# A change to a kernel

A Trainium2 kernel in raw Bass. Each change is traced through the code before it is run; then its result is given, and at the end why.

## The inputs

From the reference program:

~~~python
kernel_name = 'mk_conv_attn_hybrid_d4_conv_nhwc1024_r4_eb88f5'
~~~

The reference program's inputs, by name, type and shape:

~~~text
x: float32 [8, 16, 32, 256]
L0_conv_Wt: float32 [128, 256]
L0_conv_Wp: float32 [128, 256]
L0_conv_Wg: float32 [128, 256]
L0_conv_Ww: float32 [256, 128]
L0_conv_gamma: float32 [256]
L0_conv_beta: float32 [256]
L1_conv_Wt: float32 [128, 256]
L1_conv_Wp: float32 [128, 256]
L1_conv_Wg: float32 [128, 256]
L1_conv_Ww: float32 [256, 128]
L1_conv_gamma: float32 [256]
L1_conv_beta: float32 [256]
L2_attn_W_qkv: float32 [256, 384]
L2_attn_W_o: float32 [256, 256]
L2_ffn_proj_w: float32 [8, 256]
L2_ffn_proj_b: float32 [8]
L2_ffn_expert_bias: float32 [8]
L2_ffn_fc1_w: float32 [8, 512, 256]
L2_ffn_fc1_b: float32 [8, 512]
L2_ffn_fc2_w: float32 [8, 256, 512]
L2_ffn_fc2_b: float32 [8, 256]
L2_ffn_sh1_w: float32 [1024, 256]
L2_ffn_sh1_b: float32 [1024]
L2_ffn_sh2_w: float32 [256, 1024]
L2_ffn_sh2_b: float32 [256]
L3_attn_Wq: float32 [256, 256]
L3_attn_Wk: float32 [64, 256]
L3_attn_Wv: float32 [64, 256]
L3_attn_Wo: float32 [256, 256]
L3_attn_Wkc: float32 [4, 16]
L3_attn_Wg_slc: float32 [16, 256]
L3_attn_Wg_swa: float32 [16, 256]
L3_ffn_w1: float32 [8, 256, 1024]
L3_ffn_b1: float32 [8, 1024]
L3_ffn_w2: float32 [8, 1024, 256]
L3_ffn_b2: float32 [8, 256]
L3_ffn_gate_w: float32 [256, 8]
L3_ffn_gate_b: float32 [8]
L3_ffn_expert_biases: float32 [8]
~~~

## The kernel

This version passes the check below. Parts that the changes do not touch are left out, as marked.

~~~python
from contextlib import ExitStack
import numpy as np
import concourse.bass as bass
from concourse import mybir
F32 = mybir.dt.float32
F32R = mybir.dt.float32r
BF16 = mybir.dt.bfloat16
I32 = mybir.dt.int32
U32 = mybir.dt.uint32
ALU = mybir.AluOpType
ACT = mybir.ActivationFunctionType
AX = mybir.AxisListType
ds = bass.ds
P = 128
B, T, N, C = 8, 16, 32, 256
LAT = C // 2
S = T * N
TOK = B * S
KC = C // P
NT = TOK // P
TB = S // P
NH, NKV, HD = 16, 4, 16
GR = NH // NKV
# ... lines 24 to 28 left out
ROWS3 = 2 * P
SLOT_TILES = {2: E * ROOM, 3: EXPERT_TILES * ROWS3 // P}
DUMMY_ROWS = {2: ROOM * P, 3: 2 * P}
# ... lines 32 to 42 stand in the diff
    emb = np.concatenate([freqs, freqs], axis=-1)
    width_of = (np.arange(P) % 32 // GR, np.arange(P) % (HD // 2))
# ... lines 45 to 51 stand in the diff
        "c_expert": np.ascontiguousarray(np.broadcast_to(np.arange(E, dtype=np.float32), (P, E))),
        "c_tilestart": np.ascontiguousarray(np.broadcast_to(
            np.arange(EXPERT_TILES, dtype=np.float32) * ROWS3, (P, EXPERT_TILES))),
        "c_dummy2": (TOK + np.arange(P)[:, None] + np.arange(SLOT_TILES[2])[None, :] % ROOM * P).astype(np.float32),
        "c_dummy3": (TOK + np.arange(P)[:, None] + np.arange(SLOT_TILES[3])[None, :] % 2 * P).astype(np.float32),
        "c_bits": np.ascontiguousarray(np.broadcast_to(
# ... lines 58 to 69 left out
class Net:
    def __init__(self, nc, ctx, dram):
        self.nc, self.ctx, self.dram = nc, ctx, dram
        self.part, self.sems = 0, []
# ... lines 74 to 76 left out
        self.stats = self.sb("x_stats", [P, NT, 6], F32)
        self.xT = None
    def hold_channels(self, tag, ctx):
        self.xT = self.sb(f"{tag}_x_channels", [P, KC, TOK], F32, ctx)
    def go_on(self, engine):
        engine.sem_inc(self.going, 1)
    def sb(self, name, shape, dt, ctx=None):
        return (ctx or self.ctx).enter_context(self.nc.sbuf_tensor(name, shape, dt))
    def ps(self, name, shape, dt, ctx):
        return ctx.enter_context(self.nc.psum_tensor(name, shape, dt))
    def sem(self, name):
        semaphore = self.nc.alloc_semaphore(name=name)
        self.sems.append(semaphore)
        return semaphore
    def clear_semaphores(self):
# ... lines 92 to 95 left out
        self.going = self.sem(f"going{self.part}")
class Ahead:
    def __init__(self, net, name, ctx):
        self.net, self.name, self.ctx, self.pairs = net, name, ctx, []
        self.loaded = net.sem(f"{name}_loaded")
    def tile(self, name, shape, source=None, dt=F32):
        tile = self.net.sb(f"{self.name}_{name}", shape, dt, self.ctx)
        if source is not None:
            self.load(tile[:], source)
        return tile
# ... lines 106 to 110 left out
    def wait(self, engine):
        engine.wait_ge(self.loaded, 16 * len(self.pairs))
def load_tokens(net, ahead):
    nc = net.nc
    with ExitStack() as ctx:
        ring = [net.sb(f"load_ring{p}", [P, TB, C], F32, ctx) for p in range(2)]
        turned = net.ps("load_turned", [P, 2, KC, S], F32, ctx)
# ... lines 118 to 123 left out
        with nc.Block() as block:
            @block.sync
            def _(sp):
                sp.dma_start(net.ident[:, :], net.dram["c_ident"]).then_inc(const_in, 16)
                def load(b, p):
                    sp.dma_start(ring[p][:, :, :], x_tiles[:, ds(b * TB, TB), :]).then_inc(loaded[p], 16)
# ... lines 130 to 157 left out
            def _(act):
                with act.Fori(0, B // 2) as i:
                    for p in range(2):
                        act.wait_ge(turned_ready, i * 2 + p + 1)
                        act.activation(net.xT[:, 0, ds((i * 2 + p) * S, S)], turned[:, p, 0, :],
                                       ACT.Copy).then_inc(copied_a, 1)
            @block.vector
            def _(dve):
                with dve.Fori(0, B // 2) as i:
                    for p in range(2):
                        dve.wait_ge(turned_ready, i * 2 + p + 1)
                        dve.tensor_copy(net.xT[:, 1, ds((i * 2 + p) * S, S)],
                                        turned[:, p, 1, :]).then_inc(copied_v, 1)
# ... lines 171 to 183 left out
def token_stats(net, dve, b, done):
    for t in range(TB):
        dve.bn_stats(net.stats[:, ds(b * TB + t, 1), :], net.x[:, ds(b * TB + t, 1), :]).then_inc(done, 1)
def conv_weights(net, layer, ctx):
    ahead = Ahead(net, f"L{layer}_conv_weights", ctx)
    dram = net.dram
    ahead.w_in = ahead.tile("w_in", [P, 3, C])
# ... lines 191 to 197 stand in the diff
            ahead.load(ahead.affine[:, j, c:c + 1],
                       dram[f"L{layer}_conv_{w}"][c * P:(c + 1) * P].rearrange("(p a) -> p a", a=1))
    return ahead
# ... lines 201 to 246 stand in the diff
        sqrt_asked, sqrt_done = sem("sqrt_asked"), sem("sqrt_done")
        norm_step = sem("norm_step")
        norm_ready = sem("norm_ready")
        bn_done_a, bn_done_v = sem("bn_done_a"), sem("bn_done_v")
# ... lines 251 to 263 stand in the diff
                for j in range(3):
                    for k in range(KC):
                        bank, at = ((ps_s[:, 0, :], 2 * j + k) if 2 * j + k < 4 else (ps_s[:, 1, :], 2 * j + k - 4))
                        pe.transpose(bank[:, at * P:(at + 1) * P], w_in[:, j, k * P:(k + 1) * P], net.ident[:, :])
# ... lines 268 to 270 left out
                pe.wait_ge(w_ready, 2)
                def product(out, left, right, first=True, last=True):
                    (left_high, left_low), (right_high, right_low) = left, right
                    pe.matmul(out, left_low, right_high, start=first, stop=False)
                    pe.matmul(out, left_high, right_high, start=False, stop=False)
                    return pe.matmul(out, left_high, right_low, start=False, stop=last)
# ... lines 277 to 344 stand in the diff
                                                    normed[p][:, c, t * P:(t + 1) * P], net.ident[:, :])
                        last.then_inc(bn_turned, 1)
                    turn(0, 0, True)
                    turn(1, 1, True)
                    with pe.Fori(1, B // 2) as i:
                        for p in range(2):
# ... lines 351 to 393 stand in the diff
                if not to_tokens:
                    act.activation(net.xT[:, 0, :], net.xT[:, 0, :], ACT.Identity, bias=shift[:, 0:1],
                                   scale=scale[:, 0:1]).then_inc(bn_done_a, 1)
                else:
                    def norm0(b, p, first):
                        if not first:
                            act.wait_ge(bn_turned, b - 1)
                        act.activation(normed[p][:, 0, :], net.xT[:, 0, ds(b * S, S)], ACT.Identity,
# ... lines 402 to 408 stand in the diff
                    with act.Fori(1, B // 2) as i:
                        for p in range(2):
                            take(i * 2 + p - 2, p)
# ... lines 412 to 507 stand in the diff
                    s.did(dve.bn_aggr(mv[:, c, :], stats[:, c, :, :].rearrange("p b f -> p (b f)")))
                s.wait()
# ... lines 510 to 517 left out
                dve.tensor_tensor(shift, affine[:, 1, :], tmp, ALU.subtract).then_inc(norm_ready, 1)
                dve.wait_ge(norm_ready, 1)
                if not to_tokens:
                    dve.tensor_scalar(net.xT[:, 1, :], net.xT[:, 1, :], scale[:, 1:2], shift[:, 1:2],
                                      ALU.mult, ALU.add).then_inc(bn_done_v, 1)
                else:
                    def norm1(b, p, first):
                        if not first:
                            dve.wait_ge(bn_turned, b - 1)
                        dve.tensor_scalar(normed[p][:, 1, :], net.xT[:, 1, ds(b * S, S)], scale[:, 1:2], shift[:, 1:2],
                                          ALU.mult, ALU.add).then_inc(bn_done_v, 1)
# ... lines 529 to 542 left out
        first, second = conv_weights(net, 0, ctx), conv_weights(net, 1, ctx)
        load_tokens(net, first)
        conv_block(net, 0, False, first, ahead=second)
        conv_block(net, 1, True, second)
def layer_norm(net, tag, ahead, to_dram=None):
    nc = net.nc
    with ExitStack() as ctx:
        sb = lambda name, shape, dt=F32: net.sb(f"{tag}_{name}", shape, dt, ctx)
        sem = lambda name: net.sem(f"{tag}_{name}")
        mv = sb("mv", [P, NT, 2])
        var, root, rstd, tmp = (sb(n, [P, NT]) for n in ("var", "root", "rstd", "tmp"))
        normed = [sb(f"normed{p}", [P, TB, C]) for p in range(2)]
        turned = net.ps(f"{tag}_turned", [P, 2, KC, S], F32, ctx)
# ... lines 556 to 559 left out
        copied = sem("copied")
        stored = [sem(f"stored{p}") for p in range(2)]
        with nc.Block() as block:
            @block.vector
            def _(dve):
                for t in range(NT):
                    dve.bn_aggr(mv[:, t, :], net.stats[:, t, :]).then_inc(aggr_step, 1)
# ... lines 567 to 587 left out
            def _(pe):
                def turn(b, p, first):
                    pe.wait_ge(normed_ready, b + 1)
                    if not first:
                        pe.wait_ge(copied, b - 1)
# ... lines 593 to 603 left out
            def _(act):
                act.wait_ge(sqrt_asked, 1)
                act.activation(root[:, :], root[:, :], ACT.Sqrt).then_inc(sqrt_done, 1)
                with act.Fori(0, B // 2) as i:
                    for p in range(2):
                        act.wait_ge(turned_ready, i * 2 + p + 1)
                        act.activation(net.xT[:, :, ds((i * 2 + p) * S, S)], turned[:, p, :, :],
                                       ACT.Copy).then_inc(copied, 1)
# ... lines 612 to 624 left out
def qkv_weights(net, layer, ctx):
    ahead = Ahead(net, f"L{layer}_qkv_weights", ctx)
    dram = net.dram
    if layer == 2:
        ahead.plain = ahead.tile("plain", [P, KC, 3 * P], dram["L2_attn_W_qkv"].rearrange("(k p) n -> p k n", p=P))
    else:
        ahead.w_in = ahead.tile("w_in", [P, 3, C])
# ... lines 632 to 634 left out
        ahead.wg_in = ahead.tile("wg_in", [32, C])
        ahead.load(ahead.wg_in[0:16, :], dram["L3_attn_Wg_slc"])
        ahead.load(ahead.wg_in[16:32, :], dram["L3_attn_Wg_swa"])
        ahead.rope = ahead.tile("rope", [P, 4, S], dram["c_rope"])
    return ahead
def project_plain(net, weights, ahead, scratch, values):
    nc = net.nc
    tag = "L2_qkv"
    KV = NKV * HD
    PAIRS = B // 2
    with ExitStack() as ctx:
        sb = lambda name, shape, dt=F32: net.sb(f"{tag}_{name}", shape, dt, ctx)
        sem = lambda name: net.sem(f"{tag}_{name}")
# ... lines 648 to 657 left out
        w_ready = sem("w_ready")
        q_ready, q_high, q_rested, q_middle, q_low = (sem(f"q_{n}") for n in ("ready", "high", "rested", "middle", "low"))
        k_ready, k_high, k_rested, k_middle, k_low = (sem(f"k_{n}") for n in ("ready", "high", "rested", "middle", "low"))
# ... lines 661 to 663 left out
        with nc.Block() as block:
            @block.sync
            def _(sp):
# ... lines 667 to 673 left out
                def store_k(i):
                    sp.wait_ge(k_low, i + 1)
                    for u in range(2):
                        at = (2 * i + u) * KV
# ... lines 678 to 787 left out
def project_rotary(net, weights, ahead, scratch, values, gates):
    nc = net.nc
    tag = "L3_qkv"
    KV = NKV * HD
# ... lines 792 to 794 left out
    with ExitStack() as ctx:
        sb = lambda name, shape, dt=F32: net.sb(f"{tag}_{name}", shape, dt, ctx)
        sem = lambda name: net.sem(f"{tag}_{name}")
# ... lines 798 to 809 left out
        w_in, wg_in, rope = weights.w_in, weights.wg_in, weights.rope
        w_turned, w_ready = sem("w_turned"), sem("w_ready")
        ready, vg_ready, vg_copied, vg_turned = (sem(n) for n in ("ready", "vg_ready", "vg_copied", "vg_turned"))
        k_ready = sem("k_ready")
        cosines, sined, rotated, high, rested, middle, low = (
# ... lines 815 to 826 left out
        with nc.Block() as block:
            @block.sync
            def _(sp):
                ahead.start(sp)
                for n, o in enumerate(order):
                    sp.wait_ge(low, n + 1)
                    src = parts[n % 3]
                    if isinstance(o, str):
                        at = 4 * int(o[1]) * KV
# ... lines 836 to 931 left out
            def _(dve):
# ... lines 933 to 943 left out
                def rotate(n):
                    o = order[n]
                    at = 2 if isinstance(o, str) else 0
# ... lines 947 to 1005 left out
def attention(net, layer, weights, scratch, values, gates, out):
# ... lines 1007 to 1014 left out
    with ExitStack() as ctx:
        sb = lambda name, shape, dt=F32: net.sb(f"{tag}_{name}", shape, dt, ctx)
        sem = lambda name: net.sem(f"{tag}_{name}")
# ... lines 1018 to 1050 left out
        with nc.Block() as block:
# ... lines 1052 to 1113 left out
            def _(pe):
# ... lines 1115 to 1148 left out
                def weigh_values(u, j, kb, first):
# ... lines 1150 to 1155 left out
                    for r in range(GR):
                        src = {0: pr[:, r, :], 1: pr[:, GR + r, 0:3 * P],
# ... lines 1158 to 1229 left out
            def _(dve):
# ... lines 1231 to 1254 left out
                def split_tops(u, j, first):
# ... lines 1256 to 1258 left out
                    rows, src = top_rows[j % 2], ps_top[0:GR * TB, 0:P]
# ... lines 1260 to 1305 left out
    ahead = Ahead(net, f"L{layer}_out_weights", ctx)
    source = net.dram["L2_attn_W_o" if layer == 2 else "L3_attn_Wo"]
    ahead.w_in = ahead.tile("w_in", [P, KC, C], source.rearrange("(k p) c -> p k c", p=P))
    ahead.causal = ahead.tile("causal", [P, P], net.dram["c_causal"])
# ... lines 1310 to 1314 left out
        sb = lambda name, shape, dt=F32: net.sb(f"{tag}_{name}", shape, dt, ctx)
        sem = lambda name: net.sem(f"{tag}_{name}")
        w_in = weights.w_in
# ... lines 1318 to 1320 left out
        turned = net.ps(f"{tag}_turned", [P, KC, S], F32, ctx)
        w_ps = net.ps(f"{tag}_w_ps", [P, KC, C], F32, ctx)
        proj = [net.ps(f"{tag}_proj{p}", [P, TB, C], F32, ctx) for p in range(2)]
        w_turned, w_ready = sem("w_turned"), sem("w_ready")
        rows_ready = sem("rows_ready")
        turned_ready = sem("turned_ready")
        copied = sem("copied")
        projected = sem("projected")
        added = sem("added")
        stats_step = sem("stats_step")
# ... lines 1331 to 1350 left out
                def project(b, p, first):
                    pe.wait_ge(copied, b + 1)
                    if not first:
                        pe.wait_ge(added, b - 1)
                    for t in range(TB):
                        for k in range(KC):
                            last = pe.matmul(proj[p][:, t, :], rowsT[p][:, k, t * P:(t + 1) * P], w[:, k, :],
                                             start=k == 0, stop=k == KC - 1)
                    last.then_inc(projected, 1)
# ... lines 1360 to 1433 left out
    ahead = Ahead(net, f"L{layer}_route_constants", ctx)
    dram = net.dram
    ahead.room = ahead.tile("room", [P, C])
    if layer == 2:
        ahead.w_in = ahead.room[0:E, :]
        ahead.load(ahead.w_in, dram["L2_ffn_proj_w"])
        ahead.bits = ahead.tile("bits", [P, BITS, E], dram["c_bits"], I32)
        bias, expert_bias = dram["L2_ffn_proj_b"], dram["L2_ffn_expert_bias"]
    else:
        ahead.w_in = ahead.room[:, 0:KC * E].rearrange("p (k e) -> p k e", k=KC)
        ahead.load(ahead.w_in, dram["L3_ffn_gate_w"].rearrange("(k p) e -> p k e", p=P))
        bias, expert_bias = dram["L3_ffn_gate_b"], dram["L3_ffn_expert_biases"]
    ahead.bias_z = ahead.tile("bias_z", [P, E], bias.partition_broadcast(P))
    ahead.bias_row = ahead.tile("bias_row", [P, E], expert_bias.partition_broadcast(P))
    ahead.before = ahead.tile("before", [P, P], dram["c_before"])
    ahead.expert_no = ahead.tile("expert_no", [P, E], dram["c_expert"])
    if layer == 3:
        ahead.tile_start = ahead.tile("tile_start", [P, EXPERT_TILES], dram["c_tilestart"])
    ahead.dummy = ahead.tile("dummy", [P, SLOT_TILES[layer]], dram[f"c_dummy{layer}"])
    ahead.lane = ahead.tile("lane", [P, P], dram["c_lane"])
    return ahead
def route(net, layer, constants, tables, early_loads=(), shared=None):
# ... lines 1456 to 1459 left out
        sb = lambda name, shape, dt=F32: net.sb(f"{tag}_{name}", shape, dt, ctx)
        sem = lambda name: net.sem(f"{tag}_{name}")
# ... lines 1462 to 1480 left out
        w_in, bias_z, bias_row, before = constants.w_in, constants.bias_z, constants.bias_row, constants.before
        expert_no, lane, dummy = constants.expert_no, constants.lane, constants.dummy
        z, sig, key, first, second, chosen, tmp, weights = (
            late(n, by_tile) for n in ("z", "sig", "key", "first", "second", "chosen", "tmp", "weights"))
# ... lines 1485 to 1488 left out
        high, low = sb("high", [P, 2, NT]), sb("low", [P, 2, NT])
# ... lines 1490 to 1508 left out
        ps_out = net.ps(f"{tag}_ps_out", [P, 2, 2, S], F32, ctx)
# ... lines 1510 to 1515 left out
        w_turned, w_ready = sem("w_turned"), sem("w_ready")
# ... lines 1517 to 1531 left out
            def _(sp):
                for to, source in early_loads:
                    with nc.allow_non_contiguous_dma(reason="bias columns"):
                        sp.dma_start(to, source).then_inc(early_loaded, 16)
                if shared is not None:
                    shared.load(sp)
                if early_loads:
                    sp.wait_ge(early_loaded, len(early_loads) * 16)
# ... lines 1540 to 1612 left out
            def _(act):
                for h in range(2):
                    act.wait_ge(z_ready, h + 1)
                    act.activation(z_rows[h], ps_wide[:, h, :], ACT.Copy).then_inc(z_copied, 1)
                act.wait_ge(z_in, 1)
                act.activation(sig[:, :, :], z[:, :, :], ACT.Exp, scale=-1.0).then_inc(exp_done, 1)
                if shared is not None:
                    shared.activate(act)
# ... lines 1621 to 1890 left out
        self.net = net
        sb = lambda name, shape, dt=F32: net.sb(f"L2_shared_{name}", shape, dt, ctx)
        sem = lambda name: net.sem(f"L2_shared_{name}")
        def pair(name, shape):
            return tuple(sb(f"{name}_{part}", shape, F32R) for part in ("high", "low"))
# ... lines 1896 to 1904 left out
        self.full = [sb(f"full{j}", [P, S]) for j in range(self.RING)]
# ... lines 1906 to 1912 left out
        self.w_in = [sem(f"w_in{h}") for h in range(2)]
        self.turned, self.w_high, self.w_low = sem("turned"), sem("w_high"), sem("w_low")
# ... lines 1915 to 1922 left out
        dram, net = self.net.dram, self.net
# ... lines 1924 to 1928 left out
        with net.nc.allow_non_contiguous_dma(reason="bias columns"):
# ... lines 1930 to 1957 left out
    def product(self, pe, out, left, right, first, last):
        (left_high, left_low), (right_high, right_low) = left, right
        pe.matmul(out, left_low, right_high, start=first, stop=False)
        pe.matmul(out, left_high, right_high, start=False, stop=False)
        return pe.matmul(out, left_high, right_low, start=False, stop=last)
# ... lines 1963 to 1998 left out
        for g, ((high, low), full) in enumerate(self.weight_groups()):
# ... lines 2000 to 2016 left out
        high, low = self.x_parts[b % 2]
# ... lines 2018 to 2023 left out
        for g, ((high, low), full) in enumerate(self.weight_groups()):
# ... lines 2025 to 2028 left out
        row = self.b2_row[:, :].unsqueeze(1).to_broadcast([P, 2, C])
# ... lines 2030 to 2034 left out
    def add(self, dve, b):
        x_b = self.net.x[:, b * TB:(b + 1) * TB, :].rearrange("p (u t) c -> p u (t c)", u=2)
        dve.wait_ge(self.h_used, (b + 1) * self.SH)
        dve.tensor_tensor(x_b, self.out[:, b % 2, :, :], x_b, ALU.add).then_inc(self.added, 1)
# ... lines 2039 to 2055 left out
        self.net = net
        sb = lambda name, shape, dt=F32: net.sb(f"L3_staged_{name}", shape, dt, ctx)
# ... lines 2058 to 2063 left out
        net = self.net
# ... lines 2065 to 2069 left out
def staged_experts(net, rows, total, tables, staged):
    nc = net.nc
    tag = "L3_experts"
    FC = FF3 // P
    CH = 2
    W = CH * P
# ... lines 2076 to 2080 left out
        sb = lambda name, shape, dt=F32: net.sb(f"{tag}_{name}", shape, dt, ctx)
        sem = lambda name: net.sem(f"{tag}_{name}")
        def pair(name, shape):
            return tuple(sb(f"{name}_{part}", shape, F32R) for part in ("high", "low"))
# ... lines 2085 to 2087 left out
        xT = [pair(f"xT{j}", [P, KC, W]) for j in range(2)]
        full = sb("full", [P, FC, W])
# ... lines 2090 to 2107 left out
            def _(sp):
                for i in range(1, NS):
                    e = expert_of(sp, i)
                    if i >= 2:
                        sp.wait_ge(w1_low, KC * (i - 1))
                    sp.dma_start(staged.w1[i % 2][:, :, :], staged.w1_in[:, ds(e, 1)].rearrange("p a k f -> p (a k) f")
                                 ).then_inc(w1_in[i % 2], 16)
                    if i >= 2:
                        sp.wait_ge(w2_low, KC * (i - 1))
                    sp.dma_start(staged.w2[i % 2][:, :, :], staged.w2_in[:, ds(e, 1)].rearrange("p a j c -> p (a j) c")
                                 ).then_inc(w2_in[i % 2], 16)
# ... lines 2119 to 2147 left out
                def product(out, left, right, first, last):
                    (left_high, left_low), (right_high, right_low) = left, right
                    pe.matmul(out, left_low, right_high, start=first, stop=False)
                    pe.matmul(out, left_high, right_high, start=False, stop=False)
                    return pe.matmul(out, left_high, right_low, start=False, stop=last)
                def cut(parts, *at):
                    return tuple(part[at] for part in parts)
# ... lines 2155 to 2217 left out
                def split_x(i):
                    act.wait_ge(x_turned, i + 1)
                    if i >= 2:
                        act.wait_ge(h_ready, FC * (i - 1))
                    act.activation(xT[i % 2][0][:, :, :], ps_x[:, :, :], ACT.Copy).then_inc(x_high, 1)
# ... lines 2223 to 2266 left out
                def split_x(i):
                    high, low = xT[i % 2]
                    dve.wait_ge(x_high, i + 1)
                    dve.tensor_tensor(low[:, :, :], ps_x[:, :, :], high[:, :, :].bitcast(F32), ALU.subtract
                                      ).then_inc(x_low, 1)
# ... lines 2272 to 2308 left out
def roomy_experts(net, rows, total, tables):
    nc = net.nc
    tag = "L2_experts"
    FF, FC = 512, 4
    TILES = E * ROOM
    CH = 2
    W = CH * P
# ... lines 2316 to 2320 left out
        sb = lambda name, shape, dt=F32: net.sb(f"{tag}_{name}", shape, dt, ctx)
# ... lines 2322 to 2409 left out
                def product(out, left, right, first, last):
                    (left_high, left_low), (right_high, right_low) = left, right
                    pe.matmul(out, left_low, right_high, start=first, stop=False)
                    pe.matmul(out, left_high, right_high, start=False, stop=False)
                    return pe.matmul(out, left_high, right_low, start=False, stop=last)
                def cut(parts, *at):
                    return tuple(part[at] for part in parts)
# ... lines 2417 to 2482 left out
                def split_x(i):
                    act.wait_ge(x_turned, i + 1)
                    if i >= 2:
                        act.wait_ge(h_ready, FC * (i - 1))
                    act.activation(xT[i % 2][0][:, :, :], ps_x[:, :, :], ACT.Copy).then_inc(x_high, 1)
# ... lines 2488 to 2524 left out
                def split_x(i):
                    high, low = xT[i % 2]
                    dve.wait_ge(x_high, i + 1)
                    dve.tensor_tensor(low[:, :, :], ps_x[:, :, :], high[:, :, :].bitcast(F32), ALU.subtract
                                      ).then_inc(x_low, 1)
# ... lines 2530 to 2568 left out
        def _(sp):
            for b in range(B):
                sp.dma_start(net.x[:, b * TB:(b + 1) * TB, :],
                             total[b * S:(b + 1) * S, :].rearrange("(u p) c -> p u c", p=P)).then_inc(loaded[b], 16)
            for b in range(B):
                sp.wait_ge(loaded[b], 16)
        @block.vector
        def _(dve):
            for b in range(B):
                dve.wait_ge(loaded[b], 16)
                token_stats(net, dve, b, stats_step)
def ffn_block(net, layer, total):
    tag = f"L{layer}_moe"
    rows = net.nc.dram_tensor(f"{tag}_rows", (TOK, C), F32).ap()
# ... lines 2583 to 2610 left out
def kernel(**inputs):
# ... lines 2612 to 2616 left out
    dram = {k: nc.dram_tensor(k, v.shape, mybir.dt.from_np(v.dtype), kind="ExternalInput").ap()
# ... lines 2618 to 2623 left out
~~~

## The check

Each version is built for the chip and then run in the instruction-level simulator with its race detector on. The run must end, and the outputs must be finite and agree with the reference within bounds. A version can fail by a data race, a semaphore race, a deadlock, NaN or inf, wrong values, a read of memory that it has not written, or a refusal by the build. The simulator fills memory that was never written with NaN and refuses most reads of bytes that still belong to an earlier tile.

## Change 1, to the kernel above

~~~diff
--- before.py
+++ after.py
@@ -32,11 +32,10 @@
 BN_EPS = 1e-5
 LN_EPS = 1e-5
 def host_constants():
-    tok = np.arange(S)
-    same_time = tok[:, None] // N == tok[None, :] // N
-    same_joint = tok[:, None] % N == tok[None, :] % N
-    mix = (same_time / np.float32(N) + same_joint / np.float32(T)) / np.float32(T + N)
-    mix = mix.astype(np.float32).reshape(TB, P, S).transpose(1, 0, 2)
+    lane = np.arange(P)
+    same_time = lane[:, None] // N == lane[None, :] // N
+    same_joint = lane[:, None] % (P // T) == lane[None, :] % (P // T)
+    mask = np.stack([same_time / np.float32(N), same_joint / np.float32(T)], 1) / np.float32(T + N)
     q, k = np.arange(P)[:, None], np.arange(P)[None, :]
     inv = np.float32(1.0) / np.float32(10000.0) ** (np.arange(0, HD, 2, dtype=np.float32) / np.float32(HD))
     freqs = np.arange(S, dtype=np.float32)[:, None] * inv.astype(np.float32)
@@ -45,7 +44,7 @@
     rope = np.stack([f(emb).T[w] for w in width_of for f in (np.cos, np.sin)], 1)
     return {
         "c_ident": np.eye(P, dtype=np.float32),
-        "c_mix": np.ascontiguousarray(mix),
+        "c_mask": np.ascontiguousarray(mask.astype(np.float32)),
         "c_causal": np.where(k > q, np.float32(-1e30), np.float32(0)).astype(np.float32),
         "c_rope": np.ascontiguousarray(rope.astype(np.float32)),
         "c_before": (q < k).astype(np.float32),
@@ -191,7 +190,7 @@
     for j, w in enumerate(("Wt", "Wp", "Wg")):
         ahead.load(ahead.w_in[:, j, :], dram[f"L{layer}_conv_{w}"])
     ahead.ww_in = ahead.tile("ww_in", [P, KC, LAT], dram[f"L{layer}_conv_Ww"].rearrange("(k p) l -> p k l", p=P))
-    ahead.mix = ahead.tile("mix", [P, TB, S], dram["c_mix"])
+    ahead.mask = ahead.tile("mask", [P, 2, P], dram["c_mask"])
     ahead.affine = ahead.tile("affine", [P, 2, KC])
     for j, w in enumerate(("gamma", "beta")):
         for c in range(KC):
@@ -201,46 +200,48 @@
 def conv_block(net, layer, to_tokens, weights, ahead=None):
     nc = net.nc
     n_ = f"L{layer}"
+    JT = P // T
+    g_rows = nc.dram_tensor(f"{n_}_g_rows", (2, S, LAT), F32).ap()
     with ExitStack() as ctx:
         sb = lambda name, shape, dt=F32: net.sb(f"{n_}_{name}", shape, dt, ctx)
         sem = lambda name: net.sem(f"{n_}_{name}")
-        w_in, ww_in, mix, affine = weights.w_in, weights.ww_in, weights.mix, weights.affine
-        wT = [sb(f"wT_{part}", [P, KC, 3, LAT], F32R) for part in ("high", "low")]
+        w_in, ww_in, mask, affine = weights.w_in, weights.ww_in, weights.mask, weights.affine
+        wT = [sb(f"wT_{part}", [P, KC, 2, LAT], F32R) for part in ("high", "low")]
+        wgT = sb("wgT", [P, KC, LAT])
         wwT = [sb(f"wwT_{part}", [P, C], F32R) for part in ("high", "low")]
+        def ring(name, shape):
+            return [sb(f"{name}{p}", shape) for p in range(2)]
         def parts_of(name, shape):
             return [tuple(sb(f"{name}_{part}{p}", shape, F32R) for part in ("high", "low")) for p in range(2)]
-        xb_parts = parts_of("xb", [P, KC, S])
-        normed = [sb(f"normed{p}", [P, KC, S]) for p in range(2)] if to_tokens else None
-        theta, phi, g = parts_of("theta", [P, S]), parts_of("phi", [P, S]), parts_of("g", [P, TB, LAT])
-        mixed_full = [sb(f"mixed_full{p}", [P, TB, S]) for p in range(2)]
-        mixed = parts_of("mixed", [P, TB, S])
+        xb = parts_of("xb", [P, KC, S])
         st = parts_of("st", [P, S])
+        normed = ring("normed", [P, KC, S]) if to_tokens else None
+        theta, phi, st_full = ring("theta", [P, S]), ring("phi", [P, S]), ring("st_full", [P, S])
+        phi_joint = ring("phi_joint", [P, S])
+        g = [ring("g_by_time", [P, TB, LAT]), ring("g_by_joint", [P, TB, LAT])]
+        mixed = [ring("mixed_time", [P, TB, P]), ring("mixed_joint", [P, TB, P])]
         stats = sb("stats", [P, KC, B, 6])
         norm = sb("norm", [P, 12, KC])
         mv = sb("mv", [P, KC, 2])
-        turned = net.ps(f"{n_}_ps_turned", [P, S], F32, ctx)
+        ps_theta = net.ps(f"{n_}_ps_theta", [P, S], F32, ctx)
         ps_phi = net.ps(f"{n_}_ps_phi", [P, S], F32, ctx)
         ps_g = net.ps(f"{n_}_ps_g", [P, TB, LAT], F32, ctx)
         ps_s = net.ps(f"{n_}_ps_s", [P, 2, S], F32, ctx)
-        ps_st = net.ps(f"{n_}_ps_st", [P, S], F32, ctx)
-        ps_out = net.ps(f"{n_}_ps_out", [P, KC, S], F32, ctx)
-        ps_theta = turned
+        ps_st = net.ps(f"{n_}_ps_st", [P, 2, S], F32, ctx)
+        ps_out0 = net.ps(f"{n_}_ps_out", [P, S], F32, ctx)
+        ps_out = [ps_out0[:, :], ps_st[:, 1, :]]
         w_turned = sem("w_turned")
         w_ready = sem("w_ready")
         w_high = sem("w_high")
-        xb_ready = sem("xb_ready")
-        xb_low = sem("xb_low")
-        projected = sem("projected")
-        proj_copied = sem("proj_copied")
-        proj_low = sem("proj_low")
-        scored = sem("scored")
-        masked = sem("masked")
-        mixed_high = sem("mixed_high")
-        mixed_low_p = sem("mixed_low_p")
-        mixed_low_v = sem("mixed_low_v")
-        st_ready = sem("st_ready")
+        xb_high, xb_low = sem("xb_high"), sem("xb_low")
+        theta_ready, phi_ready, g_ready = sem("theta_ready"), sem("phi_ready"), sem("g_ready")
+        theta_copied, phi_copied, g_copied = sem("theta_copied"), sem("phi_copied"), sem("g_copied")
+        g_stored, g_turned = [sem(f"g_stored{p}") for p in range(2)], [sem(f"g_turned{p}") for p in range(2)]
+        scored = [sem("scored_time"), sem("scored_joint")]
+        masked = [sem("masked_time"), sem("masked_joint")]
+        st_ready = [sem("st_ready_time"), sem("st_ready_joint")]
         st_copied = sem("st_copied")
-        st_low = sem("st_low")
+        st_summed, st_high, st_low = sem("st_summed"), sem("st_high"), sem("st_low")
         out_ready = sem("out_ready")
         out_added = sem("out_added")
         stats_step = sem("stats_step")
@@ -251,13 +252,26 @@
         bn_turned = sem("bn_turned")
         bn_copied = sem("bn_copied")
         stats_done = sem("stats_done")
-        LOW_P = 2
         mean, var, root, inv, scale, shift, tmp = (norm[:, j, :] for j in range(7))
+        def by_joint(row):
+            return row.rearrange("p (i u j) -> p u i j", u=TB, j=JT)
         with nc.Block() as block:
             @block.sync
             def _(sp):
                 if ahead is not None:
                     ahead.start(sp)
+                for b in range(B):
+                    p, n = b % 2, b // 2 + 1
+                    sp.wait_ge(g_copied, b + 1)
+                    if b >= 2:
+                        sp.wait_ge(g_turned[p], 16 * TB * (n - 1))
+                    sp.dma_start(g_rows[p].rearrange("(t p) l -> p t l", p=P), g[0][p][:, :, :]).then_inc(g_stored[p], 16)
+                    sp.wait_ge(g_stored[p], 16 * n)
+                    if b >= 2:
+                        sp.wait_ge(st_ready[1], b - 1)
+                    for u in range(TB):
+                        sp.dma_start(g[1][p][:, u, :], g_rows[p].rearrange("(i u j) l -> u i j l", u=TB, j=JT)[u]
+                                     ).then_inc(g_turned[p], 16)
             @block.tensor
             def _(pe):
                 weights.wait(pe)
@@ -277,68 +291,77 @@
                 def cut(parts, *at):
                     return tuple(part[at] for part in parts)
                 every = slice(None)
-                def project(b, p, first):
-                    pe.wait_ge(xb_ready, b + 1)
+                def project(b):
+                    p = b % 2
+                    pe.wait_ge(xb_high, b + 1)
                     pe.wait_ge(xb_low, b + 1)
-                    for j, out in enumerate((ps_theta, ps_phi)):
-                        if not first:
-                            pe.wait_ge(proj_low, b * 3 + j - 2)
+                    for j, (out, copied, ready) in enumerate(((ps_theta, theta_copied, theta_ready),
+                                                              (ps_phi, phi_copied, phi_ready))):
+                        if b:
+                            pe.wait_ge(copied, b * (j + 1))
                         for k in range(KC):
-                            last = product(out[:, :], cut(wT, every, k, j, every), cut(xb_parts[p], every, k, every),
+                            last = product(out[:, :], cut(wT, every, k, j, every), cut(xb[p], every, k, every),
                                            k == 0, k == KC - 1)
-                        last.then_inc(projected, 1)
-                    if not first:
-                        pe.wait_ge(proj_low, b * 3)
+                        last.then_inc(ready, 1)
+                def make_g(b):
+                    if b:
+                        pe.wait_ge(g_copied, b)
                     for t in range(TB):
+                        at = slice(b * S + t * P, b * S + (t + 1) * P)
                         for k in range(KC):
-                            last = product(ps_g[:, t, :], cut(xb_parts[p], every, k, slice(t * P, (t + 1) * P)),
-                                           cut(wT, every, k, 2, every), k == 0, k == KC - 1)
-                    last.then_inc(projected, 1)
-                def score(b, p, first):
-                    pe.wait_ge(proj_low, b * 3 + 2)
-                    for kb in range(TB):
-                        if not (first and kb < 2):
-                            pe.wait_ge(masked, b * TB + kb - 1)
-                        product(ps_s[:, kb % 2, :], cut(phi[p], every, slice(kb * P, (kb + 1) * P)),
-                                cut(theta[p], every, every)).then_inc(scored, 1)
-                def weigh(b, p, first):
-                    pe.wait_ge(proj_low, b * 3 + 3)
-                    pe.wait_ge(mixed_low_p, b + 1)
-                    pe.wait_ge(mixed_low_v, b + 1)
-                    if not first:
-                        pe.wait_ge(st_low, b)
-                    for kb in range(TB):
-                        last = product(ps_st[:, :], cut(g[p], every, kb, every), cut(mixed[p], every, kb, every),
-                                       kb == 0, kb == TB - 1)
-                    last.then_inc(st_ready, 1)
-                def output(b, p, first):
+                            last = pe.matmul(ps_g[:, t, :], net.xT[:, k, at], wgT[:, k, :], start=k == 0, stop=k == KC - 1)
+                    last.then_inc(g_ready, 1)
+                def score(b):
+                    p = b % 2
+                    pe.wait_ge(theta_copied, b + 1)
+                    pe.wait_ge(phi_copied, 2 * b + 2)
+                    for m in range(2):
+                        if b:
+                            pe.wait_ge(masked[m], b)
+                        for t in range(TB):
+                            at = slice(t * P, (t + 1) * P)
+                            left = (phi, phi_joint)[m][p][:, at]
+                            right = theta[p][:, at] if m == 0 else by_joint(theta[p][:, :])[:, t]
+                            last = pe.matmul(ps_s[:, m, at], left, right, start=True, stop=True)
+                        last.then_inc(scored[m], 1)
+                def weigh(b):
+                    p = b % 2
+                    for m in range(2):
+                        pe.wait_ge(masked[m], b + 1)
+                        if m == 1:
+                            pe.wait_ge(g_turned[p], 16 * TB * (b // 2 + 1))
+                        if b:
+                            pe.wait_ge(st_summed, b)
+                            if m == 1:
+                                pe.wait_ge(out_added, b * KC)
+                        for t in range(TB):
+                            last = pe.matmul(ps_st[:, m, t * P:(t + 1) * P], g[m][p][:, t, :], mixed[m][p][:, t, :],
+                                             start=True, stop=True)
+                        last.then_inc(st_ready[m], 1)
+                def output(b):
                     pe.wait_ge(st_low, b + 1)
-                    if not first:
-                        pe.wait_ge(out_added, b * KC)
+                    if b:
+                        pe.wait_ge(out_added, b * KC - 1)
                     for c in range(KC):
-                        product(ps_out[:, c, :], cut(wwT, every, slice(c * P, (c + 1) * P)),
-                                cut(st[p], every, every)).then_inc(out_ready, 1)
-                project(0, 0, True)
-                score(0, 0, True)
-                project(1, 1, False)
-                weigh(0, 0, True)
-                score(1, 1, False)
-                output(0, 0, True)
-                with pe.Fori(1, B // 2) as i:
-                    for p in range(2):
-                        project(i * 2 + p, p, False)
-                        weigh(i * 2 + p - 1, 1 - p, False)
-                        score(i * 2 + p, p, False)
-                        output(i * 2 + p - 1, 1 - p, False)
-                weigh(B - 1, 1, False)
-                output(B - 1, 1, False)
+                        product(ps_out[c], cut(wwT, every, slice(c * P, (c + 1) * P)),
+                                cut(st[b % 2], every, every)).then_inc(out_ready, 1)
+                for b in range(B + 1):
+                    if b < B:
+                        project(b)
+                    if b:
+                        weigh(b - 1)
+                    if b < B:
+                        make_g(b)
+                        score(b)
+                    if b:
+                        output(b - 1)
                 if to_tokens:
                     def turn(b, p, first):
                         pe.wait_ge(bn_done_a, b + 1)
                         pe.wait_ge(bn_done_v, b + 1)
                         if not first:
                             pe.wait_ge(bn_copied, b - 1)
-                        dst = (ps_out, ps_s)[p]
+                        dst = (ps_st, ps_s)[p]
                         for t in range(TB):
                             for c in range(KC):
                                 last = pe.transpose(dst[:, t // 2, (t % 2) * C + c * P:(t % 2) * C + (c + 1) * P],
@@ -351,43 +374,43 @@
                             turn(i * 2 + p, p, False)
             @block.scalar
             def _(act):
-                def fetch(b, p, first):
-                    if not first:
-                        act.wait_ge(projected, b * 3 - 3)
-                    act.activation(xb_parts[p][0][:, :, :], net.xT[:, :, ds(b * S, S)], ACT.Copy).then_inc(xb_ready, 1)
-                def copy_projections(b, p, first):
-                    for j, (src, dst) in enumerate(((ps_theta, theta), (ps_phi, phi), (ps_g, g))):
-                        act.wait_ge(projected, b * 3 + j + 1)
-                        if j == 0 and not first:
-                            act.wait_ge(st_ready, b - 1)
-                        act.activation(dst[p][0][:], src[:], ACT.Copy).then_inc(proj_copied, 1)
-                def copy_st(b, p):
-                    act.wait_ge(st_ready, b + 1)
-                    act.activation(st[p][0][:, :], ps_st[:, :], ACT.Copy).then_inc(st_copied, 1)
-                def copy_mixed(b, p, first):
-                    if not first:
-                        act.wait_ge(st_ready, b - 1)
-                    for kb in range(TB):
-                        act.wait_ge(masked, b * TB + kb + 1)
-                        act.activation(mixed[p][0][:, kb, :], mixed_full[p][:, kb, :], ACT.Copy).then_inc(mixed_high, 1)
-                def element(b, p, first=False, last=False):
-                    copy_projections(b, p, first)
-                    copy_st(b - 1, 1 - p)
-                    if not last:
-                        fetch(b + 1, 1 - p, False)
-                    copy_mixed(b, p, first)
+                def split_x(b):
+                    if b >= 2:
+                        act.wait_ge(phi_ready, b - 1)
+                    act.activation(xb[b % 2][0][:, :, :], net.xT[:, :, b * S:(b + 1) * S], ACT.Copy).then_inc(xb_high, 1)
+                def copy_projections(b):
+                    p = b % 2
+                    act.wait_ge(theta_ready, b + 1)
+                    if b >= 2:
+                        act.wait_ge(scored[1], b - 1)
+                    act.activation(theta[p][:, :], ps_theta[:, :], ACT.Copy).then_inc(theta_copied, 1)
+                    act.wait_ge(phi_ready, b + 1)
+                    act.activation(phi[p][:, :], ps_phi[:, :], ACT.Copy).then_inc(phi_copied, 1)
+                    act.activation(phi_joint[p][:, :].rearrange("p (u i j) -> p u i j", u=TB, j=JT),
+                                   by_joint(ps_phi[:, :]), ACT.Copy).then_inc(phi_copied, 1)
+                def copy_g(b):
+                    p = b % 2
+                    act.wait_ge(g_ready, b + 1)
+                    if b >= 2:
+                        act.wait_ge(st_ready[0], b - 1)
+                        act.wait_ge(g_stored[p], 16 * (b // 2))
+                    act.activation(g[0][p][:, :, :], ps_g[:, :, :], ACT.Copy).then_inc(g_copied, 1)
+                def split_st(b):
+                    act.wait_ge(st_summed, b + 1)
+                    if b >= 2:
+                        act.wait_ge(out_ready, KC * (b - 1))
+                    act.activation(st[b % 2][0][:, :], st_full[b % 2][:, :], ACT.Copy).then_inc(st_high, 1)
                 act.wait_ge(w_ready, 2)
-                fetch(0, 0, True)
-                fetch(1, 1, True)
-                copy_projections(0, 0, True)
-                copy_mixed(0, 0, True)
-                element(1, 1, first=True)
-                with act.Fori(1, B // 2 - 1) as i:
-                    for p in range(2):
-                        element(i * 2 + p, p)
-                element(B - 2, 0)
-                element(B - 1, 1, last=True)
-                copy_st(B - 1, 1)
+                split_x(0)
+                for b in range(B + 1):
+                    if b + 1 < B:
+                        split_x(b + 1)
+                    if b < B:
+                        copy_projections(b)
+                    if b:
+                        split_st(b - 1)
+                    if b < B:
+                        copy_g(b)
                 act.wait_ge(sqrt_asked, 1)
                 act.activation(root, root, ACT.Sqrt).then_inc(sqrt_done, 1)
                 act.wait_ge(norm_ready, 1)
@@ -402,7 +425,7 @@
                                        bias=shift[:, 0:1], scale=scale[:, 0:1]).then_inc(bn_done_a, 1)
                     def take(b, p):
                         act.wait_ge(bn_turned, b + 1)
-                        act.activation(net.x[:, ds(b * TB, TB), :], (ps_out, ps_s)[p][:, :, :].rearrange(
+                        act.activation(net.x[:, ds(b * TB, TB), :], (ps_st, ps_s)[p][:, :, :].rearrange(
                             "p b (t c) -> p (b t) c", c=C), ACT.Copy).then_inc(bn_copied, 1)
                     norm0(0, 0, True)
                     norm0(1, 1, True)
@@ -412,96 +435,63 @@
                             norm0(i * 2 + p, p, False)
                     take(B - 2, 0)
                     take(B - 1, 1)
-            @block.gpsimd
-            def _(pool):
-                def low_x(b, p):
-                    pool.wait_ge(xb_ready, b + 1)
-                    net.go_on(pool)
-                    pool.tensor_tensor(xb_parts[p][1][:, :, :], net.xT[:, :, ds(b * S, S)],
-                                       xb_parts[p][0][:, :, :].bitcast(F32), ALU.subtract
-                                       ).then_inc(xb_low, 1)
-                def low_mixed(b, p):
-                    for kb in range(LOW_P):
-                        pool.wait_ge(mixed_high, b * TB + kb + 1)
-                        net.go_on(pool)
-                        last = pool.tensor_tensor(mixed[p][1][:, kb, :], mixed_full[p][:, kb, :],
-                                                  mixed[p][0][:, kb, :].bitcast(F32), ALU.subtract)
-                    last.then_inc(mixed_low_p, 1)
-                low_x(0, 0)
-                low_x(1, 1)
-                low_mixed(0, 0)
-                low_x(2, 0)
-                low_mixed(1, 1)
-                with pool.Fori(1, B // 2 - 1) as i:
-                    for p in range(2):
-                        low_x(i * 2 + p + 1, 1 - p)
-                        low_mixed(i * 2 + p, p)
-                low_x(B - 1, 1)
-                low_mixed(B - 2, 0)
-                low_mixed(B - 1, 1)
             @block.vector
             def _(dve):
                 dve.wait_ge(w_turned, 1)
-                pairs = [([w[:, :, :, :].rearrange("p k j l -> p j k l")[:, 0:2, :, :] for w in wT],
+                dve.tensor_copy(wgT[:, :, :], ps_s[:, 1, 0:2 * P].rearrange("p (k l) -> p k l", k=KC)).then_inc(w_ready, 1)
+                pairs = [([w[:, :, :, :].rearrange("p k j l -> p j k l") for w in wT],
                           ps_s[:, 0, :].rearrange("p (j k l) -> p j k l", j=2, k=KC)),
-                         ([w[:, :, 2, :] for w in wT], ps_s[:, 1, 0:2 * P].rearrange("p (k l) -> p k l", k=KC)),
                          ([w[:, :] for w in wwT], ps_s[:, 1, 2 * P:4 * P])]
                 for (high, _), full in pairs:
                     dve.tensor_copy(high, full).then_inc(w_high, 1)
                 for n, ((high, low), full) in enumerate(pairs):
                     dve.wait_ge(w_high, n + 1)
                     last = dve.tensor_tensor(low, full, high.bitcast(F32), ALU.subtract)
-                last.then_inc(w_ready, 2)
+                last.then_inc(w_ready, 1)
                 weights.wait(dve)
-                def mask(b, p, first, tiles):
-                    if not first and 0 in tiles:
-                        dve.wait_ge(mixed_low_p, b - 1)
-                        dve.wait_ge(mixed_low_v, b - 1)
-                    for kb in tiles:
-                        dve.wait_ge(scored, b * TB + kb + 1)
-                        dve.tensor_tensor(mixed_full[p][:, kb, :], ps_s[:, kb % 2, :], mix[:, kb, :],
-                                          ALU.mult).then_inc(masked, 1)
+                def low_x(b):
+                    high, low = xb[b % 2]
+                    dve.wait_ge(xb_high, b + 1)
+                    dve.tensor_tensor(low[:, :, :], net.xT[:, :, b * S:(b + 1) * S], high[:, :, :].bitcast(F32),
+                                      ALU.subtract).then_inc(xb_low, 1)
+                def sum_st(b):
+                    p = b % 2
+                    dve.wait_ge(st_ready[0], b + 1)
+                    dve.tensor_copy(st_full[p][:, :], ps_st[:, 0, :]).then_inc(st_copied, 1)
+                    dve.wait_ge(st_ready[1], b + 1)
+                    dve.wait_ge(st_copied, b + 1)
+                    full = by_joint(st_full[p][:, :])
+                    turned = ps_st[:, 1, :].rearrange("p (u i j) -> p u i j", u=TB, j=JT)
+                    dve.tensor_tensor(full, turned, full, ALU.add).then_inc(st_summed, 1)
+                def low_st(b):
+                    high, low = st[b % 2]
+                    dve.wait_ge(st_high, b + 1)
+                    dve.tensor_tensor(low[:, :], st_full[b % 2][:, :], high[:, :].bitcast(F32), ALU.subtract
+                                      ).then_inc(st_low, 1)
+                def apply_mask(b):
+                    for m in range(2):
+                        dve.wait_ge(scored[m], b + 1)
+                        dve.tensor_tensor(mixed[m][b % 2][:, :, :], ps_s[:, m, :].rearrange("p (t q) -> p t q", q=P),
+                                          mask[:, m:m + 1, :].to_broadcast([P, TB, P]), ALU.mult).then_inc(masked[m], 1)
                 def add(b):
                     for c in range(KC):
                         dve.wait_ge(out_ready, b * KC + c + 1)
-                        x_c = net.xT[:, c, ds(b * S, S)]
-                        dve.tensor_tensor(x_c, ps_out[:, c, :], x_c, ALU.add).then_inc(out_added, 1)
+                        x_c = net.xT[:, c, b * S:(b + 1) * S]
+                        dve.tensor_tensor(x_c, ps_out[c], x_c, ALU.add).then_inc(out_added, 1)
                         dve.wait_ge(out_added, b * KC + c + 1)
-                        dve.bn_stats(stats[:, c, ds(b, 1), :], x_c).then_inc(stats_step, 1)
-                def low_projections(b, p, which):
-                    for j in which:
-                        src, dst = ((ps_theta, theta), (ps_phi, phi), (ps_g, g))[j]
-                        dve.wait_ge(proj_copied, b * 3 + j + 1)
-                        dve.tensor_tensor(dst[p][1][:], src[:], dst[p][0][:].bitcast(F32), ALU.subtract
-                                          ).then_inc(proj_low, 1)
-                def low_st(b, p):
-                    dve.wait_ge(st_copied, b + 1)
-                    dve.tensor_tensor(st[p][1][:, :], ps_st[:, :], st[p][0][:, :].bitcast(F32), ALU.subtract
-                                      ).then_inc(st_low, 1)
-                def low_mixed(b, p):
-                    for kb in range(LOW_P, TB):
-                        dve.wait_ge(mixed_high, b * TB + kb + 1)
-                        last = dve.tensor_tensor(mixed[p][1][:, kb, :], mixed_full[p][:, kb, :],
-                                                 mixed[p][0][:, kb, :].bitcast(F32), ALU.subtract)
-                    last.then_inc(mixed_low_v, 1)
-                def element(b, p, first=False):
-                    low_projections(b, p, (0, 1))
-                    mask(b, p, first, (0, 1))
-                    low_st(b - 1, 1 - p)
-                    mask(b, p, first, range(2, TB))
-                    low_projections(b, p, (2,))
-                    low_mixed(b, p)
-                    add(b - 1)
-                low_projections(0, 0, (0, 1))
-                mask(0, 0, True, range(TB))
-                low_projections(0, 0, (2,))
-                low_mixed(0, 0)
-                element(1, 1, first=True)
-                with dve.Fori(1, B // 2) as i:
-                    for p in range(2):
-                        element(i * 2 + p, p)
-                low_st(B - 1, 1)
-                add(B - 1)
+                        dve.bn_stats(stats[:, c, b:b + 1, :], x_c).then_inc(stats_step, 1)
+                low_x(0)
+                for b in range(B + 1):
+                    if b:
+                        sum_st(b - 1)
+                    if b + 1 < B:
+                        low_x(b + 1)
+                    if b:
+                        low_st(b - 1)
+                    if b < B:
+                        apply_mask(b)
+                    if b:
+                        add(b - 1)
                 s = Order(dve, norm_step)
                 dve.wait_ge(stats_step, B * KC)
                 for c in range(KC):
~~~

### Trace

1. Hunks in order.
 - Host: `c_mix` [P,TB,S] becomes `c_mask` [P,2,P], in the dictionary and in `conv_weights`.
 - Allocation: DRAM `g_rows` (2,S,LAT). `wT` shrinks to two weights and `wgT` is fp32. New rings are `theta`, `phi`, `st_full`, `phi_joint`, `g[m]`, `mixed[m]`. PSUM is `ps_theta`, `ps_phi`, `ps_g`, `ps_s`(2), `ps_st`(2), `ps_out0`; `ps_out[1]` is `ps_st[:, 1, :]`. Semaphores are renamed and split.
 - sync: g goes to DRAM and back in joint order.
 - tensor: `project`, `make_g`, `score`, `weigh`, `output`, and `turn` into `ps_st`/`ps_s`.
 - scalar: `split_x`, `copy_projections`, `copy_g`, `split_st`, `take`.
 - gpsimd: block removed.
 - vector: weight split, `low_x`, `sum_st`, `low_st`, `apply_mask`, `add`.

2. Is the mask the same arithmetic? A token is time*32+joint. Same-time groups are 32 contiguous tokens, so tile t of 128 holds four whole groups and the full matrix is block diagonal: `lane // N` matches. For joints, `by_joint` splits token = i*32 + u*8 + j with 16 i, 4 u, 8 j. Tile u has lane i*8+j, and equal joint means equal lane % 8 = `P // T`. Weights 1/N and 1/T over (T+N) are those of the old sum. Diagonal elements get both terms, once per m. The values agree.

3. Does g arrive in the same lane order? The store `"(t p) l -> p t l"` puts token t*128+p at row t*128+p. The load takes `"(i u j) l -> u i j l"`[u], so lane i*8+j of `g[1][p][:, u, :]` gets token i*32+u*8+j. `phi_joint` is written `"p (u i j)"` from `by_joint(ps_phi)`, and theta is read as `by_joint(theta)[:, t]`, 16 by 8. All agree. `sum_st` adds `ps_st[:, 1]` viewed (u i j) into `by_joint(st_full)`, which restores token order.

4. Operand legality. `sum_st` has one PSUM input and one SBUF input, each with three free dims; the existing weight split `"p k j l -> p j k l"` also uses three. Its SBUF input and output are the same elements. Matmul moving [P,16,8] writes an output of [P,128]: 128 columns on both sides. The joint DMA pairs [128,128] with [16,8,128]: 16384 elements on both, last dim contiguous, SBUF partitions through dim 0. Whether the builder demands equal shapes is not shown and the Trainium skill does not say; this stays as a residual risk.

5. Space. Banks: 1+1+1+2+2+1 = 8, the same as 1+1+1+2+1+2. SBUF shrinks: mixed buffers alone go from 16384+32768 bytes to 8192. The mask is 1024 bytes instead of 8192. No growth question remains.

6. Weights. `wgT` is copied from `ps_s[:, 1, 0:2*P]`, where j=2 gives 2j+k-4 = 0,1. Its increment is 1 and the last low part's is 1, giving the 2 both PE and ACT await. The highs use `w_high` 1 and 2 for two pairs. `project` indexes j 0 and 1 only, and `make_g` uses `wgT`. Every piece is written before use.

7. DMA semaphores. b=0: store, `g_stored[0]`>=16, four loads, 64. b=1 uses index 1. b=2: n=2 and waits `g_turned[0]`>=64 before storing over the row buffer. Can later loads fill PE's wait of 64? They are issued only after that wait on all 64, so no. b=7: n=4, PE waits 16*4*4=256 on index 1. Overwriting `g[1][p]` at b=2 waits `st_ready[1]`>=1, which is element 0. `copy_g(2)` waits `st_ready[0]`>=1 and `g_stored[0]`>=16, so both readers of `g[0][0]` are done. Every load is awaited by PE, b=6 and 7 included, so none outlives the block.

8. Input and projection buffers. `split_x(2)` waits `phi_ready`>=1, the last reader of `xb[0]`, because `make_g` reads `net.xT`. `low_x(2)` follows `xb_high`>=3. `project(b)` waits `theta_copied`>=b and `phi_copied`>=2b, so both copies out of `ps_phi` are done. `copy_projections(2)` waits `scored[1]`>=1, set by PE after all score matmuls of element 0; it covers theta, phi and `phi_joint`. `make_g(b)` waits `g_copied`>=b.

9. Does `apply_mask(b)` overwrite `mixed[m][p]` while `weigh(b-2)` reads? It waits `scored[m]`>=b+1, issued after that weigh; the Trainium skill's TensorE page says matmuls start and complete in program order. Closed. `score(b)` waits `masked[m]`>=b before rewriting each `ps_s` bank.

10. The shared bank `ps_st[:, 1]`. `weigh(0)` writes it; `sum_st(0)` reads it after `st_ready[1]`>=1 and increments `st_summed`. ACT's `split_st` then gives `st_high`, DVE `st_low`=1, and only then `output(0)` writes c=1 there. `add(0)` reads it, `out_added`=2. `weigh(1)` m=1 waits `out_added`>=2. For `output(1)`, waiting only `out_added`>=1 covers c=0's bank, and c=1 is already covered by that weigh. At the last trip `weigh(7)` waits 14. Bank 0 of `ps_st` is rewritten after `st_summed`>=b. While PE writes m=1, DVE may read m=0, a different bank. Each of the four column groups per bank is one matmul with start, so cleared bits lose nothing.

11. `st` buffers. `sum_st` waits `st_copied`>=b+1 before its read of `st_full`, so the same-engine read is ordered. At element 2 the old `st_full[0]` was read by `split_st(0)`, whose `st_high` DVE already awaited in `low_st(0)`. `split_st(2)` waits `out_ready`>=2, element 0's outputs.

12. Deadlock trace, trip b=1.
 - PE does `project(1)` then `weigh(0)`, needing `masked`=1 (DVE trip 0) and `g_turned`=64 (ACT's `copy_g(0)` in trip 0).
 - ACT issues `split_x(2)` and `copy_projections(1)`, then awaits `st_summed`=1, which DVE's first item, `sum_st(0)`, gives. DVE `low_x(2)` has `xb_high`=3.
 - `low_st(0)` follows; PE meanwhile does `make_g(1)` and `score(1)`, whose theta copy precedes `split_st` on ACT. `apply_mask(1)`, `output(0)`, `add(0)` follow.
 - Trip 2 repeats with `out_added`=2 and `st_summed`=1 met. Trip 8 has `weigh(7)`, `sum_st(7)`, `split_st(7)`, `low_st(7)`, `output(7)`, `add(7)`: all partners exist. No cycle.

13. `net.xT`. `add(b)` writes element b after `output(b)`, hence after `make_g(b)`, `split_x(b)` and `low_x(b)`. `stats_step` reaches 16 = `B * KC`. For the turns, `ps_st` has the [P,2,S] shape that `take` reads, and PE waits both bn_done counts, after the last `add`. Removing gpsimd also removes `xb_low`'s pool increment; DVE supplies it. Semaphores grow by nine per layer. Lines that clear and recycle them are left out, but nothing printed shows them running out.

14. Precision: g, scores and weighing now use plain fp32 operands in place of split products, and projections keep the split. Nothing points to larger errors.

15. Weighing: no fault found. The riskiest new access is `ps_out[1]` in `ps_st` bank 1, closed by `pe.wait_ge(out_added, b * KC)` and by `st_low`. What remains is builder acceptance of the differently shaped DMA and matmul operands. The forecast is that it passes.

Verdict before the run: it passes the check (chance of passing: 80 in 100).

### Result

The version failed with a data race.

~~~text
RaceCondition: Single-core race (core 0)
READ(L0_g_by_time0) without proper synchronization with prior op WRITE(L0_g_by_time0) which is Activation instruction #14, but this READ is only synchronized with Activation instructions through #13.
Prior Instruction I-800 : ACT Activation wait:S[L0_g_ready]>=1 out=[dt.float32@L0_g_by_time0_set:[[512, 128], [1, 512]]] in=[dt.float32@L0_ps_g_set:[[512, 128], [1, 512]], 0, 1, 0] func=ActivationFunctionType.Copy  update:S[L0_g_copied]++1
Current Instruction I-375 :  PE Matmult wait:S[L0_masked_time]>=1 out=[dt.float32@L0_ps_st_set:[[1024, 128], [1, 128]]] in=[dt.float32@L0_mixed_time0_set:[[512, 128], [1, 128]], dt.float32@L0_g_by_time0_set:[[512, 128], [1, 128]]] start_tensor_calc=True stop_tensor_calc=True tile_size=(128, 128) tile_position=(0, 0) 
~~~

## Trying a fix

No step of the trace found this fault. In `weigh(0)`, PE's read I-375 of `L0_g_by_time0` uses `g[0][0]`, written by Activation #14, which is `copy_g(0)`; PE is synchronized through #13. That fits `split_x(0)`, `split_x(1)` and the three projection copies as #9 to #13, after eight copies in `load_tokens`. `score(0)` waits `phi_copied`>=2, and `masked[0]`>=1 proves the mask product, before which DVE has no wait on `g_copied`. Neither covers the later `g_copied` increment. The change gave `weigh` a `g_turned` wait for m == 1 alone, and `make_g(1)`, which waits `g_copied`>=1, comes after `weigh(0)`. PE must have `g_copied`>=b+1 before m == 0's matmuls. Waiting there keeps the time branch independent of the DRAM round trip, unlike moving the `g_turned` wait. The other printed ring reads already have waits.

~~~diff
--- before.py
+++ after.py
@@ -327,4 +327,5 @@
                 def weigh(b):
                     p = b % 2
+                    pe.wait_ge(g_copied, b + 1)
                     for m in range(2):
                         pe.wait_ge(masked[m], b + 1)
~~~

`copy_g(b)` is the b+1st increment of `g_copied`, so the wait covers the write that `weigh(b)` reads. It closes no cycle: ACT reaches `copy_g(b)` after `split_st(b-1)`, whose inputs come from `weigh(b-1)`, and `make_g(b)` precedes `weigh(b)` by a trip. No buffer or semaphore is added. The remaining risk is a fault hidden behind this one, chiefly in the g round trip, the joint views or the bank shared by `ps_out[1]`; the orders recounted there hold. Chance of passing: 88 in 100.

The patched version passed the check.

The run bears out the missing wait. The patch cures the fault: it adds one wait on the write that m == 0 reads, and gives up no overlap or part of the change. The patched version was not run on a chip. The count in the cause, "after eight copies in `load_tokens`", is likely rather than proven, since it assumes that the left-out lines before `copy_g(0)` add no Activation instruction.

## Why change 1 failed

The deciding rule is on the Trainium skill's architecture page: each engine has its own instruction stream, and engines synchronize only through semaphores. On a chip the same order is missing, so PE could multiply stale or half-written g; how often it would was not run. Before the change, `pe.wait_ge(proj_low, b * 3 + 3)` protected the g read, because DVE's third low part follows ACT's `proj_copied` for g.

The trace in hindsight. Step 12 lists the waits of the whole call rightly, "`weigh(0)`, needing `masked`=1 (DVE trip 0) and `g_turned`=64 (ACT's `copy_g(0)` in trip 0)", and its finding of no cycle holds. It did not separate the two passes of the m loop: `if m == 1:` guards the `g_turned` wait, so m=0 runs without it.

Step 7 tested `g[0][p]` only for overwriting after its readers, and step 9 only the `mixed` operand of the same matmul. No step paired the first write of `g[0][0]` with its first PE read. Step 15 went wrong: its "no fault found", its claim that only builder acceptance remained and its forecast of a pass rest on that gap.

The printed orders showed it: on PE `weigh(b - 1)` precedes `make_g(b)`, which held the PE program's only wait on `g_copied`, and on ACT `copy_g(b)` comes last in the trip, after everything `score(b)` depends on. Element 7 has no later `make_g` at all. The operand shapes that step 4 left open stopped neither the build nor the patched version. The recounted totals (mixed bytes, nine more semaphores, 14 at the last weigh) hold.

To carry over. When one wait for all projections is split into a semaphore per operand, list for each instruction that reads those operands, per branch of the loop, the wait that orders each operand's producer on another engine before the read; a wait that only a later pass reaches does not cover a read in an earlier pass.
